# Re-timing the slot tables of the input projection, convolution and first SiLU across TensorE and ScalarE in the mixing phase

A Trainium2 kernel in raw Bass, reviewed for correctness before it was run.

## The reference

~~~python
import numpy as np
import jax
import jax.numpy as jnp
def _softmax(x, axis=-1):
    return jax.nn.softmax(x, axis=axis)
def _gelu(x):
    return jax.nn.gelu(x, approximate=True)
def _silu(x):
    return jax.nn.silu(x)
def _sigmoid(x):
    return jax.nn.sigmoid(x)
def _layernorm(x, axis=-1, eps=1e-05):
    m = jnp.mean(x, axis=axis, keepdims=True)
    v = jnp.var(x, axis=axis, keepdims=True)
    return (x - m) / jnp.sqrt(v + eps)
def _scatter_add(tgt, idx, src, axis=0):
    return tgt.at[idx].add(src)
def _segment_sum(src, seg, n):
    return jax.ops.segment_sum(src, seg, n)
kernel_name = 'mk_cond_seq_d2_seqx_r2_47a4c6'
def setup_inputs(seed: int=0):
    np.random.seed(seed)
    _w = jnp.asarray
    def _rec_inputs():
        import jax
        import jax.numpy as jnp
        _rk = jax.random.key(seed)
        x = -0.0003929 + 0.9999 * jax.random.normal(jax.random.fold_in(_rk, 1), (8, 512, 512), jnp.float32)
        _lenS = 512 - jax.random.randint(jax.random.fold_in(_rk, 7), (8,), 0, max(1, 512 // 4) + 1, jnp.int32)
        _lenS2 = 512 - jax.random.randint(jax.random.fold_in(_rk, 8), (8,), 0, max(1, 512 // 4) + 1, jnp.int32)
        cond_2048 = 0.00782532 + 1.00527 * jax.random.normal(jax.random.fold_in(_rk, 11), (8, 1024), jnp.float32)
        _validS = jnp.arange(512)[None, :] < _lenS[:, None]
        _validS2 = jnp.arange(512)[None, :] < _lenS2[:, None]
        _causal = jnp.tril(jnp.ones((512, 512), dtype=bool))
        mask_BxS_ik0 = jnp.where(jnp.broadcast_to(_validS[:, :], (8, 512)), 0, 1).astype(jnp.int32)
        return (x, cond_2048, mask_BxS_ik0)
    x, cond_2048, mask_BxS_ik0 = _rec_inputs()
    def _L0_cond_setup():
        import jax, jax.numpy as jnp
        import numpy as np
        H = 16
        LN_EPS = 1e-05
        def _layernorm(x, scale, bias):
            mu = jnp.mean(x, axis=-1, keepdims=True)
            var = jnp.var(x, axis=-1, keepdims=True)
            return (x - mu) * jax.lax.rsqrt(var + LN_EPS) * scale + bias
        key = jax.random.key(seed)
        ks = jax.random.split(key, 8)
        B, T, D, E = (4, 2048, 512, 1024)
        s = 0.02
        return {'x': jax.random.normal(ks[0], (B, T, D), jnp.float32), 'emb': jax.random.normal(ks[1], (B, E), jnp.float32), 'src_mask': jax.random.randint(ks[2], (B, T), 0, 2).astype(jnp.int32), 'norm_scale': jnp.ones((D,), jnp.float32), 'norm_bias': jnp.zeros((D,), jnp.float32), 'Wq': jax.random.normal(ks[3], (D, D), jnp.float32) * s, 'bq': jnp.zeros((D,), jnp.float32), 'Wk': jax.random.normal(ks[4], (D, D), jnp.float32) * s, 'bk': jnp.zeros((D,), jnp.float32), 'Wv': jax.random.normal(ks[5], (D, D), jnp.float32) * s, 'bv': jnp.zeros((D,), jnp.float32), 'film_emb_W': jax.random.normal(ks[6], (E, 2 * D), jnp.float32) * s, 'film_emb_b': jnp.zeros((2 * D,), jnp.float32), 'film_norm_scale': jnp.ones((D,), jnp.float32), 'film_norm_bias': jnp.zeros((D,), jnp.float32), 'film_out_W': jax.random.normal(ks[7], (D, D), jnp.float32) * s, 'film_out_b': jnp.zeros((D,), jnp.float32)}
    _L0_cond_all = _L0_cond_setup()
    _L0_cond_in = {k: v for k, v in _L0_cond_all.items() if k in ('norm_scale', 'norm_bias', 'Wq', 'bq', 'Wk', 'bk', 'Wv', 'bv', 'film_emb_W', 'film_emb_b', 'film_norm_scale', 'film_norm_bias', 'film_out_W', 'film_out_b')}
    del _L0_cond_all
    def _L1_cond_setup():
        import jax, jax.numpy as jnp
        import numpy as np
        D = 512
        H = 8
        DI = 1024
        DT_RANK = 64
        N = 16
        K = 4
        EPS = 1e-05
        def _ln(x, g, b):
            mu = jnp.mean(x, axis=-1, keepdims=True)
            var = jnp.mean(jnp.square(x - mu), axis=-1, keepdims=True)
            return (x - mu) * jax.lax.rsqrt(var + EPS) * g + b
        def _attention(xm, Wqkv, bqkv, Wproj, bproj):
            b, s, d = xm.shape
            hd = d // H
            qkv = (xm @ Wqkv + bqkv).reshape(b, s, 3, H, hd)
            q = jnp.transpose(qkv[:, :, 0], (0, 2, 1, 3))
            k = jnp.transpose(qkv[:, :, 1], (0, 2, 1, 3))
            v = jnp.transpose(qkv[:, :, 2], (0, 2, 1, 3))
            att = jax.nn.softmax(jnp.einsum('bhqd,bhkd->bhqk', q * hd ** (-0.5), k), axis=-1)
            out = jnp.einsum('bhqk,bhkd->bhqd', att, v)
            out = jnp.transpose(out, (0, 2, 1, 3)).reshape(b, s, d)
            return out @ Wproj + bproj
        def _mamba(xm, W_in, W_conv, b_conv, W_x, W_dt, b_dt, A_log, D_param, W_out):
            b, s, _ = xm.shape
            xz = xm @ W_in
            xr, z = jnp.split(xz, 2, axis=-1)
            xt = jnp.transpose(xr, (0, 2, 1))
            xt = jax.lax.conv_general_dilated(xt, W_conv, window_strides=(1,), padding=[(K - 1, 0)], dimension_numbers=('NCH', 'OIH', 'NCH'), feature_group_count=DI)
            xt = xt + b_conv[None, :, None]
            u = jax.nn.silu(jnp.transpose(xt, (0, 2, 1)))
            x_dbl = u @ W_x
            dt, Bm, Cm = jnp.split(x_dbl, [DT_RANK, DT_RANK + N], axis=-1)
            delta = jax.nn.softplus(dt @ W_dt + b_dt)
            A = -jnp.exp(A_log)
            def step(h, inp):
                d_t, B_t, C_t, u_t = inp
                dA = jnp.exp(d_t[:, :, None] * A[None])
                h = dA * h + (d_t * u_t)[:, :, None] * B_t[:, None, :]
                y = jnp.sum(h * C_t[:, None, :], axis=-1)
                return (h, y)
            xs = (jnp.transpose(delta, (1, 0, 2)), jnp.transpose(Bm, (1, 0, 2)), jnp.transpose(Cm, (1, 0, 2)), jnp.transpose(u, (1, 0, 2)))
            h0 = jnp.zeros((b, DI, N), xm.dtype)
            _, ys = jax.lax.scan(step, h0, xs)
            y = jnp.transpose(ys, (1, 0, 2)) + u * D_param
            y = y * jax.nn.silu(z)
            return y @ W_out
        key = jax.random.key(seed)
        ks = jax.random.split(key, 20)
        w = lambda k, shp, s=0.02: jax.random.normal(k, shp, dtype=jnp.float32) * s
        inp = {'x': jax.random.normal(ks[0], (4, 512, D), dtype=jnp.float32), 'c': jax.random.normal(ks[1], (4, 2 * D), dtype=jnp.float32), 'ln1_g': jnp.ones((D,), jnp.float32), 'ln1_b': jnp.zeros((D,), jnp.float32), 'Wqkv': w(ks[2], (D, 3 * D)), 'bqkv': jnp.zeros((3 * D,), jnp.float32), 'Wproj': w(ks[3], (D, D)), 'bproj': jnp.zeros((D,), jnp.float32), 'W_ada': w(ks[4], (2 * D, 3 * D)), 'b_ada': jnp.zeros((3 * D,), jnp.float32), 'W_in': w(ks[5], (D, 2 * DI)), 'W_conv': w(ks[6], (DI, 1, K), 0.2), 'b_conv': jnp.zeros((DI,), jnp.float32), 'W_x': w(ks[7], (DI, DT_RANK + 2 * N)), 'W_dt': w(ks[8], (DT_RANK, DI), 0.1), 'b_dt': jnp.full((DI,), -4.0, jnp.float32), 'A_log': jnp.broadcast_to(jnp.log(jnp.arange(1, N + 1, dtype=jnp.float32)), (DI, N)).copy(), 'D_param': jnp.ones((DI,), jnp.float32), 'W_out': w(ks[9], (DI, D)), 'ln2_g': jnp.ones((2 * D,), jnp.float32), 'ln2_b': jnp.zeros((2 * D,), jnp.float32), 'W_full': w(ks[10], (2 * D, D)), 'b_full': jnp.zeros((D,), jnp.float32)}
        return inp
    _L1_cond_all = _L1_cond_setup()
    _L1_cond_in = {k: v for k, v in _L1_cond_all.items() if k in ('ln1_g', 'ln1_b', 'Wqkv', 'bqkv', 'Wproj', 'bproj', 'W_ada', 'b_ada', 'W_in', 'W_conv', 'b_conv', 'W_x', 'W_dt', 'b_dt', 'A_log', 'D_param', 'W_out', 'ln2_g', 'ln2_b', 'W_full', 'b_full')}
    del _L1_cond_all
    return {'x': x, 'cond_2048': cond_2048, 'mask_BxS_ik0': mask_BxS_ik0, 'L0_cond_norm_scale': _L0_cond_in['norm_scale'], 'L0_cond_norm_bias': _L0_cond_in['norm_bias'], 'L0_cond_Wq': _L0_cond_in['Wq'], 'L0_cond_bq': _L0_cond_in['bq'], 'L0_cond_Wk': _L0_cond_in['Wk'], 'L0_cond_bk': _L0_cond_in['bk'], 'L0_cond_Wv': _L0_cond_in['Wv'], 'L0_cond_bv': _L0_cond_in['bv'], 'L0_cond_film_emb_W': _L0_cond_in['film_emb_W'], 'L0_cond_film_emb_b': _L0_cond_in['film_emb_b'], 'L0_cond_film_norm_scale': _L0_cond_in['film_norm_scale'], 'L0_cond_film_norm_bias': _L0_cond_in['film_norm_bias'], 'L0_cond_film_out_W': _L0_cond_in['film_out_W'], 'L0_cond_film_out_b': _L0_cond_in['film_out_b'], 'L1_cond_ln1_g': _L1_cond_in['ln1_g'], 'L1_cond_ln1_b': _L1_cond_in['ln1_b'], 'L1_cond_Wqkv': _L1_cond_in['Wqkv'], 'L1_cond_bqkv': _L1_cond_in['bqkv'], 'L1_cond_Wproj': _L1_cond_in['Wproj'], 'L1_cond_bproj': _L1_cond_in['bproj'], 'L1_cond_W_ada': _L1_cond_in['W_ada'], 'L1_cond_b_ada': _L1_cond_in['b_ada'], 'L1_cond_W_in': _L1_cond_in['W_in'], 'L1_cond_W_conv': _L1_cond_in['W_conv'], 'L1_cond_b_conv': _L1_cond_in['b_conv'], 'L1_cond_W_x': _L1_cond_in['W_x'], 'L1_cond_W_dt': _L1_cond_in['W_dt'], 'L1_cond_b_dt': _L1_cond_in['b_dt'], 'L1_cond_A_log': _L1_cond_in['A_log'], 'L1_cond_D_param': _L1_cond_in['D_param'], 'L1_cond_W_out': _L1_cond_in['W_out'], 'L1_cond_ln2_g': _L1_cond_in['ln2_g'], 'L1_cond_ln2_b': _L1_cond_in['ln2_b'], 'L1_cond_W_full': _L1_cond_in['W_full'], 'L1_cond_b_full': _L1_cond_in['b_full']}
def reference(x, cond_2048, mask_BxS_ik0, L0_cond_norm_scale, L0_cond_norm_bias, L0_cond_Wq, L0_cond_bq, L0_cond_Wk, L0_cond_bk, L0_cond_Wv, L0_cond_bv, L0_cond_film_emb_W, L0_cond_film_emb_b, L0_cond_film_norm_scale, L0_cond_film_norm_bias, L0_cond_film_out_W, L0_cond_film_out_b, L1_cond_ln1_g, L1_cond_ln1_b, L1_cond_Wqkv, L1_cond_bqkv, L1_cond_Wproj, L1_cond_bproj, L1_cond_W_ada, L1_cond_b_ada, L1_cond_W_in, L1_cond_W_conv, L1_cond_b_conv, L1_cond_W_x, L1_cond_W_dt, L1_cond_b_dt, L1_cond_A_log, L1_cond_D_param, L1_cond_W_out, L1_cond_ln2_g, L1_cond_ln2_b, L1_cond_W_full, L1_cond_b_full):
    import jax
    import jax.numpy as jnp
    def _L0_cond_ref(x, emb, src_mask, norm_scale, norm_bias, Wq, bq, Wk, bk, Wv, bv, film_emb_W, film_emb_b, film_norm_scale, film_norm_bias, film_out_W, film_out_b):
        import jax, jax.numpy as jnp
        import numpy as np
        H = 16
        LN_EPS = 1e-05
        def _layernorm(x, scale, bias):
            mu = jnp.mean(x, axis=-1, keepdims=True)
            var = jnp.var(x, axis=-1, keepdims=True)
            return (x - mu) * jax.lax.rsqrt(var + LN_EPS) * scale + bias
        B, T, D = x.shape
        dh = D // H
        xn = _layernorm(x, norm_scale, norm_bias)
        q = xn @ Wq + bq
        k = xn @ Wk + bk
        v = xn @ Wv + bv
        mask = (src_mask == 1)[:, :, None]
        k = jnp.where(mask, -jnp.inf, k)
        v = jnp.where(mask, 0.0, v)
        q = q.reshape(B, T, H, dh).transpose(0, 2, 1, 3)
        k = k.reshape(B, T, H, dh).transpose(0, 2, 1, 3)
        v = v.reshape(B, T, H, dh).transpose(0, 2, 1, 3)
        q = jax.nn.softmax(q, axis=-1)
        k = jax.nn.softmax(k, axis=2)
        attn = jnp.einsum('bhse,bhsd->bhed', k, v)
        y = jnp.einsum('bhtd,bhed->bhte', q, attn)
        y = y.transpose(0, 2, 1, 3).reshape(B, T, D)
        emb_out = jax.nn.silu(emb) @ film_emb_W + film_emb_b
        scale, shift = jnp.split(emb_out, 2, axis=-1)
        h = _layernorm(y, film_norm_scale, film_norm_bias) * (1.0 + scale[:, None, :]) + shift[:, None, :]
        h = jax.nn.silu(h) @ film_out_W + film_out_b
        return x + h
    def _L1_cond_ref(x, c, ln1_g, ln1_b, Wqkv, bqkv, Wproj, bproj, W_ada, b_ada, W_in, W_conv, b_conv, W_x, W_dt, b_dt, A_log, D_param, W_out, ln2_g, ln2_b, W_full, b_full):
        import jax, jax.numpy as jnp
        import numpy as np
        D = 512
        H = 8
        DI = 1024
        DT_RANK = 64
        N = 16
        K = 4
        EPS = 1e-05
        def _ln(x, g, b):
            mu = jnp.mean(x, axis=-1, keepdims=True)
            var = jnp.mean(jnp.square(x - mu), axis=-1, keepdims=True)
            return (x - mu) * jax.lax.rsqrt(var + EPS) * g + b
        def _attention(xm, Wqkv, bqkv, Wproj, bproj):
            b, s, d = xm.shape
            hd = d // H
            qkv = (xm @ Wqkv + bqkv).reshape(b, s, 3, H, hd)
            q = jnp.transpose(qkv[:, :, 0], (0, 2, 1, 3))
            k = jnp.transpose(qkv[:, :, 1], (0, 2, 1, 3))
            v = jnp.transpose(qkv[:, :, 2], (0, 2, 1, 3))
            att = jax.nn.softmax(jnp.einsum('bhqd,bhkd->bhqk', q * hd ** (-0.5), k), axis=-1)
            out = jnp.einsum('bhqk,bhkd->bhqd', att, v)
            out = jnp.transpose(out, (0, 2, 1, 3)).reshape(b, s, d)
            return out @ Wproj + bproj
        def _mamba(xm, W_in, W_conv, b_conv, W_x, W_dt, b_dt, A_log, D_param, W_out):
            b, s, _ = xm.shape
            xz = xm @ W_in
            xr, z = jnp.split(xz, 2, axis=-1)
            xt = jnp.transpose(xr, (0, 2, 1))
            xt = jax.lax.conv_general_dilated(xt, W_conv, window_strides=(1,), padding=[(K - 1, 0)], dimension_numbers=('NCH', 'OIH', 'NCH'), feature_group_count=DI)
            xt = xt + b_conv[None, :, None]
            u = jax.nn.silu(jnp.transpose(xt, (0, 2, 1)))
            x_dbl = u @ W_x
            dt, Bm, Cm = jnp.split(x_dbl, [DT_RANK, DT_RANK + N], axis=-1)
            delta = jax.nn.softplus(dt @ W_dt + b_dt)
            A = -jnp.exp(A_log)
            def step(h, inp):
                d_t, B_t, C_t, u_t = inp
                dA = jnp.exp(d_t[:, :, None] * A[None])
                h = dA * h + (d_t * u_t)[:, :, None] * B_t[:, None, :]
                y = jnp.sum(h * C_t[:, None, :], axis=-1)
                return (h, y)
            xs = (jnp.transpose(delta, (1, 0, 2)), jnp.transpose(Bm, (1, 0, 2)), jnp.transpose(Cm, (1, 0, 2)), jnp.transpose(u, (1, 0, 2)))
            h0 = jnp.zeros((b, DI, N), xm.dtype)
            _, ys = jax.lax.scan(step, h0, xs)
            y = jnp.transpose(ys, (1, 0, 2)) + u * D_param
            y = y * jax.nn.silu(z)
            return y @ W_out
        ada = jax.nn.silu(c) @ W_ada + b_ada
        shift, scale, gate = jnp.split(ada, 3, axis=1)
        xn = _ln(x, ln1_g, ln1_b)
        xm = xn * (1.0 + scale[:, None, :]) + shift[:, None, :]
        attn_out = _attention(xm, Wqkv, bqkv, Wproj, bproj)
        ssm_out = _mamba(xm, W_in, W_conv, b_conv, W_x, W_dt, b_dt, A_log, D_param, W_out)
        combined = jnp.concatenate([ssm_out, attn_out], axis=-1)
        full = jax.nn.silu(_ln(combined, ln2_g, ln2_b) @ W_full + b_full)
        return x + gate[:, None, :] * full
    x = _L0_cond_ref(x, cond_2048, mask_BxS_ik0, L0_cond_norm_scale, L0_cond_norm_bias, L0_cond_Wq, L0_cond_bq, L0_cond_Wk, L0_cond_bk, L0_cond_Wv, L0_cond_bv, L0_cond_film_emb_W, L0_cond_film_emb_b, L0_cond_film_norm_scale, L0_cond_film_norm_bias, L0_cond_film_out_W, L0_cond_film_out_b)
    x = _L1_cond_ref(x, cond_2048, L1_cond_ln1_g, L1_cond_ln1_b, L1_cond_Wqkv, L1_cond_bqkv, L1_cond_Wproj, L1_cond_bproj, L1_cond_W_ada, L1_cond_b_ada, L1_cond_W_in, L1_cond_W_conv, L1_cond_b_conv, L1_cond_W_x, L1_cond_W_dt, L1_cond_b_dt, L1_cond_A_log, L1_cond_D_param, L1_cond_W_out, L1_cond_ln2_g, L1_cond_ln2_b, L1_cond_W_full, L1_cond_b_full)
    return x
_drawn_inputs = setup_inputs
def setup_inputs(seed=0):
    import zlib
    import numpy as np
    out = dict(_drawn_inputs(seed))
    spreads = {'L0_cond_norm_scale': (1.0, 0.2),
     'L0_cond_norm_bias': (0.0, 0.1),
     'L0_cond_bq': (0.0, 0.268),
     'L0_cond_bk': (0.0, 2.0),
     'L0_cond_bv': (0.0, 0.1),
     'L0_cond_film_emb_b': (0.0, 0.1),
     'L0_cond_film_norm_scale': (1.0, 0.2),
     'L0_cond_film_norm_bias': (0.0, 0.273),
     'L0_cond_film_out_b': (0.0, 0.1),
     'L1_cond_ln1_g': (1.0, 0.6),
     'L1_cond_ln1_b': (0.0, 0.379),
     'L1_cond_bqkv': (0.0, 2.0),
     'L1_cond_bproj': (0.0, 2.0),
     'L1_cond_b_ada': (0.0, 0.1),
     'L1_cond_b_conv': (0.0, 0.8),
     'L1_cond_b_dt': (-4.0, 0.6),
     'L1_cond_D_param': (1.0, 0.6),
     'L1_cond_ln2_g': (1.0, 0.578),
     'L1_cond_ln2_b': (0.0, 0.636),
     'L1_cond_b_full': (0.0, 0.36)}
    factors = {'L1_cond_W_conv': 2.846,
     'L1_cond_W_x': 8.0,
     'L1_cond_W_dt': 8.0,
     'L1_cond_A_log': 8.0,
     'L1_cond_Wqkv': 8.0,
     'L1_cond_Wproj': 8.0}
    for name, (base, spread) in spreads.items():
        noise = np.random.default_rng([zlib.crc32(name.encode()), seed]).standard_normal(out[name].shape)
        drawn = base * np.exp(spread * noise) if base else spread * noise
        out[name] = jnp.asarray(drawn.astype(out[name].dtype))
    for name, factor in factors.items():
        out[name] = (out[name] * factor).astype(out[name].dtype)
    return out
~~~

## The kernel before

This version passed the check below.

Parts that the change does not touch are left out, as marked.

~~~python
from contextlib import ExitStack
import numpy as np
import concourse.bass as bass
from concourse import mybir
ALU = mybir.AluOpType
ACT = mybir.ActivationFunctionType
F32 = mybir.dt.float32
I32 = mybir.dt.int32
AX = mybir.AxisListType.X
P = 128
B, T, D, E = 8, 512, 512, 1024
TT, DC, EC = T // P, D // P, E // P
H0, DH0 = 16, 32
H1, DH1 = 8, 64
DI, N, RANK, TAPS = 1024, 16, 64, 4
IC = DI // P
XD = RANK + 2 * N
EPS = 1e-5
EXP_AND_LN = "natural_log_exp_and_others"
LN_NEAR_1 = "natural_log"
MASKED = -float(2 ** 100)
VECTORS = [
# ... lines 23 to 28 left out
COL, NCOL = {}, 0
# ... lines 30 to 33 left out
NCUR = VALID + TT
# ... lines 35 to 64 left out
def build(nc, a, out):
    ctx = ExitStack()
    with ctx:
        def sem(name, c=ctx):
            return c.enter_context(nc.semaphore(name))
        def sb(name, shape, dt=F32, c=ctx):
            return c.enter_context(nc.sbuf_tensor(name, shape, dt))
        x1_d = nc.dram_tensor("x1_d", (B, T, D), F32, kind="Internal").ap()
        xm_d = nc.dram_tensor("xm_d", (B, P, DC, T), F32, kind="Internal").ap()
        attn_d = nc.dram_tensor("attn_d", (B, T, D), F32, kind="Internal").ap()
        gate_d = nc.dram_tensor("gate_d", (B, D), F32, kind="Internal").ap()
        b_d = nc.dram_tensor("b_d", (B, N, T), F32, kind="Internal").ap()
        diag_d = nc.dram_tensor("diag_d", (2, P, IC // 2, TAPS, P), F32, kind="Internal").ap()
        space = ctx.enter_context(nc.psum_tensor("bank", [P, 8, 512], F32))
# ... lines 79 to 106 left out
        with early:
            X = sb("X", [P, TT, D], c=early)
# ... lines 109 to 111 left out
def setup(nc, a, bank, ident, cols, bq8, aneg, convw, per_batch, gate_d, diag_d, X, load, arrived):
    ctx = ExitStack()
    with ctx:
        def sem(name):
            return ctx.enter_context(nc.semaphore(name))
        def sb(name, shape, dt=F32):
            return ctx.enter_context(nc.sbuf_tensor(name, shape, dt))
# ... lines 119 to 241 left out
def attend(nc, a, bank, ident, cols, col, bq8, per_batch, x1_d, xm_d, attn_d, X, W, load, load_wide, arrived):
    ctx = ExitStack()
    with ctx:
        def sem(name):
            return ctx.enter_context(nc.semaphore(name))
        def sb(name, shape, dt=F32):
            return ctx.enter_context(nc.sbuf_tensor(name, shape, dt))
        wqkv, wproj = W["L1_cond_Wqkv"], W["L1_cond_Wproj"]
        bias = {k: sb(f"bias_{k}", [P, D]) for k in ("q", "v", "film", "proj")}
        H = sb("H", [P, TT, D])
        NT = sb("NT", [P, DC, T])
        KT = sb("KT", [P, DC, T])
        Q = sb("Q", [P, TT, D])
        QT = KT
        V = sb("V", [P, TT, D])
        ATT = sb("ATT", [P, DC, P])
# ... lines 258 to 263 left out
        XM = sb("XM", [P, DC, T])
        Q2, K2 = sb("Q2", [P, DC, T]), sb("K2", [P, DC, T])
        V2 = sb("V2", [P, TT, D])
        PR = sb("PR", [P, 2, 2, TT, T])
        PT = sb("PT", [P, 2, 2, T])
        nsmax, rsum, rrec = (sb(k, [P, 2, TT, 2]) for k in ("nsmax", "rsum", "rrec"))
        OUT = PR[:, 0, 0]
# ... lines 271 to 289 left out
        PAIRS = H1 // 2
# ... lines 291 to 293 left out
        O_V, O_PV, O_P = 0, TT, TT + PAIRS
# ... lines 295 to 299 left out
        SLOTS = 1 + H1 * TT
# ... lines 301 to 588 left out
                            if n is not None:
                                l0(n, 2 + (hp * TT + k) * 2)
                    for t in range(TT):
                        dve.wait_ge(o_full, b * 2 * TT + TT + t + 1)
                        nc.vector.tensor_tensor(OUT[:, t, :], vp_bank[t % 2][:], bias["proj"][:], ALU.add).then_inc(o_done, 1)
                dve.wait_ge(bias_in, 4 * 16)
                dve.wait_ge(blocks_done, P // DH0)
                l0_begin(0)
                l0_alone(l0, 0)
                for b in range(B - 1):
                    l1(b, b + 1)
                l1(B - 1, None)
            @block.tensor
            def _(pe):
                def turn(dst, src, c):
                    for t in range(TT):
                        last = nc.tensor.transpose(dst[:, t * P:(t + 1) * P], src[:, t, c * P:(c + 1) * P], ident[:])
                    return last
                def product(dst, lhs, rhs):
                    for c in range(DC):
                        last = nc.tensor.matmul(dst[:], lhs(c), rhs(c), start=(c == 0), stop=(c == DC - 1))
                    return last
                def l0(n, g):
                    def m1_free(i):
                        pe.wait_ge(m1_done, n * M1 + max(i - 1, 0))
                    def turns(i):
                        pe.wait_ge(t1_done, n * T1 + i)
                    def t1_free(i):
                        pe.wait_ge(t1_done, n * T1 + max(i - 1, 0))
                    if S_TURN_X <= g < S_TURN_X + DC:
                        if g == S_TURN_X:
                            pe.wait_ge(xhat, n * TT + TT)
                        t1_free(T1_X + g - S_TURN_X)
                        turn(turn_bank[(g - S_TURN_X) % 2], H, g - S_TURN_X).then_inc(t1_full, 1)
                    if S_E <= g < S_E + TT:
                        t = g - S_E
                        if t == 0:
                            pe.wait_ge(knorm, n * DC + DC)
                        t1_free(T1_E + t)
                        for c in range(DC):
                            last = nc.tensor.transpose(turn_bank[t % 2][:, c * P:(c + 1) * P], KT[:, c, t * P:(t + 1) * P], ident[:])
                        last.then_inc(t1_full, 1)
                    if S_K <= g < S_K + DC:
                        c = g - S_K
                        if c == 0:
                            turns(T1_X + DC)
                        m1_free(M1_K + c)
                        product(m1_bank[c % 2], lambda k: W["L0_cond_Wk"][:, k, c * P:(c + 1) * P], lambda k: NT[:, k, :]).then_inc(m1_full, 1)
                    for s, i, w in ((S_Q, M1_Q, "L0_cond_Wq"), (S_V, M1_V, "L0_cond_Wv")):
                        if s <= g < s + TT:
                            t = g - s
                            m1_free(i + t)
                            product(m1_bank[t % 2], lambda k: NT[:, k, t * P:(t + 1) * P], lambda k: W[w][:, k, :]).then_inc(m1_full, 1)
                    if S_TURN_Q <= g < S_TURN_Q + DC // 2:
                        for c in range(2 * (g - S_TURN_Q), 2 * (g - S_TURN_Q) + 2):
                            if c == 0:
                                pe.wait_ge(qexp, n * TT + TT)
                            t1_free(T1_Q + c)
                            turn(turn_bank[c % 2], Q, c).then_inc(t1_full, 1)
                    if g == S_ATT:
                        turns(T1_Q + DC)
                        pe.wait_ge(m1_done, n * M1 + M1_ATT)
                        for c in range(DC):
                            f = slice(c * P, (c + 1) * P)
                            for s in range(TT):
                                last = nc.tensor.matmul(m1_bank[0][:, f], V[:, s, f], H[:, s, f], start=(s == 0), stop=(s == TT - 1))
                        last.then_inc(m1_full, 1)
                    if S_Y <= g < S_Y + TT // 2:
                        if g == S_Y:
                            pe.wait_ge(m1_done, n * M1 + M1_ATT + 1)
                        for t in range(2 * (g - S_Y), 2 * (g - S_Y) + 2):
                            m1_free(M1_Y + t)
                            for c in range(DC):
                                last = nc.tensor.matmul(m1_bank[(t + 1) % 2][:, c * P:(c + 1) * P], QT[:, c, t * P:(t + 1) * P],
                                                        ATT[:, c, :], start=True, stop=True)
                            last.then_inc(m1_full, 1)
                    if g == S_TURN_Y:
                        pe.wait_ge(yhat, n * TT + TT)
                        for c in range(DC):
                            t1_free(T1_Y + c)
                            turn(turn_bank[c % 2], H, c).then_inc(t1_full, 1)
                    if S_F <= g < S_F + TT:
                        t = g - S_F
                        if t == 0:
                            turns(T1_Y + DC)
                        m1_free(M1_F + t)
                        product(m1_bank[(t + 1) % 2], lambda k: NT[:, k, t * P:(t + 1) * P], lambda k: W["L0_cond_film_out_W"][:, k, :]).then_inc(m1_full, 1)
                    if S_TURN_X1 <= g < S_TURN_X1 + DC // 2:
                        if g == S_TURN_X1:
                            pe.wait_ge(x1hat, n * TT + TT)
                        for c in range(2 * (g - S_TURN_X1), 2 * (g - S_TURN_X1) + 2):
                            t1_free(T1_X1 + c)
                            turn(turn_bank[c % 2], H, c).then_inc(t1_full, 1)
                def l1(b, n):
                    pe.wait_ge(t1_done, (b + 1) * T1)
                    pe.wait_ge(o_done, b * O)
                    for i in range(2 * DC):
                        pe.wait_ge(t2_done, b * T2 + max(i - 1, 0))
                        product(qk_bank[i % 2], lambda k: wqkv[:, k, i * P:(i + 1) * P], lambda k: XM[:, k, :]).then_inc(t2_full, 1)
                    def scores(hp, t):
                        pe.wait_ge(pexp, b * SC + (hp * TT + t) * 2)
                        for e in range(2):
                            s = slice(e * DH1, e * DH1 + DH1)
                            nc.tensor.matmul(sc_bank[e][:], Q2[s, hp, t * P:(t + 1) * P], K2[s, hp, :],
                                             start=True, stop=True).then_inc(sc_full, 1)
                    def turns(hp, k, e):
                        pe.wait_ge(pnorm, b * SC + (hp + 1) * 2 * TT)
                        pe.wait_ge(pt_done, b * PTN + (hp * TT + k) * 2 + e)
                        for t in range(TT):
                            last = nc.tensor.transpose(pt_bank[:, t * P:(t + 1) * P], PR[:, hp % 2, e, t, k * P:(k + 1) * P], ident[:])
                        last.then_inc(pt_full, 1)
                    def weighted(hp, k):
                        pe.wait_ge(pt_done, b * PTN + (hp * TT + k + 1) * 2)
                        if k == 0:
                            pe.wait_ge(o_done, b * O + O_PV + hp)
                        for e in range(2):
                            f = slice((2 * hp + e) * DH1, (2 * hp + e + 1) * DH1)
                            last = nc.tensor.matmul(o_bank[e * DH1:(e + 1) * DH1, :], V2[:, k, f], PT[:, k % 2, e, :],
                                                    start=(k == 0), stop=(k == TT - 1))
                        last.then_inc(pv_done, 1)
                    pe.wait_ge(t2_done, (b + 1) * T2)
                    for t in range(TT):
                        scores(0, t)
                        pe.wait_ge(o_done, b * O + O_V + max(t - 1, 0))
                        product(vp_bank[t % 2], lambda k: XM[:, k, t * P:(t + 1) * P], lambda k: wqkv[:, k, 2 * D:3 * D]).then_inc(o_full, 1)
                    if n is not None:
                        l0(n, 0)
                    pe.wait_ge(o_done, b * O + O_V + TT)
                    for hp in range(PAIRS):
                        for k in range(TT):
                            if hp + 1 < PAIRS:
                                scores(hp + 1, k)
                            turns(hp, k, 0)
                            if n is not None:
                                l0(n, 1 + (hp * TT + k) * 2)
                            turns(hp, k, 1)
                            if hp or k:
                                weighted(*((hp, k - 1) if k else (hp - 1, TT - 1)))
                            if n is not None:
                                l0(n, 2 + (hp * TT + k) * 2)
                    weighted(PAIRS - 1, TT - 1)
                    pe.wait_ge(o_done, b * O + O_P)
                    for t in range(TT):
                        pe.wait_ge(o_done, b * O + O_P + max(t - 1, 0))
                        product(vp_bank[t % 2], lambda k: Q2[:, k, t * P:(t + 1) * P], lambda k: wproj[:, k, :]).then_inc(o_full, 1)
                pe.wait_ge(blocks_done, P // DH0)
                for name in ("L0_cond_Wk", "L0_cond_Wq", "L0_cond_Wv", "L0_cond_film_out_W"):
                    pe.wait_ge(arrived[name], 16)
                l0_alone(l0, 0)
                for name in ("L1_cond_Wqkv", "L1_cond_Wproj"):
                    pe.wait_ge(arrived[name], 16)
                for b in range(B - 1):
                    l1(b, b + 1)
                l1(B - 1, None)
def mix(nc, a, out, space, bank, ident, col, aneg, convw, x1_d, xm_d, attn_d, gate_d, b_d, diag_d, wide, load_wide, arrived):
    ctx = ExitStack()
    with ctx:
        def sem(name):
            return ctx.enter_context(nc.semaphore(name))
        def sb(name, shape, dt=F32):
            return ctx.enter_context(nc.sbuf_tensor(name, shape, dt))
        HC, UC = IC // 2, IC // 4
        UNITS, SLOTS, DEEP = 2 * N, 2 * N, 6
        TURNED, ADDED = (N + 1) * TT, (N - 1) * TT
        w_x = sb("w_x", [P, IC, XD])
        w_dt = sb("w_dt", [RANK, DI])
        bias_full = sb("bias_full", [P, D])
        gate = sb("gate", [P, D])
        XM = sb("XM2", [P, DC, T])
        U = sb("U", [P, IC, T])
        G = sb("G", [P, IC, T])
        ZS = sb("ZS", [P, 3, HC, T])
        delta = sb("delta", [P, IC, T])
        DU = sb("DU", [P, IC, T])
        brep = sb("brep", [P, 3, T])
        HS = sb("HS", [P, DEEP, UC, T])
        acc = sb("acc", [P, TT, HC * P])
        comb = sb("comb", [P, TT, 2 * D])
        e_abs = sb("e_abs", [P, HC, T])
        xdbl = sb("xdbl", [XD, T])
        C = sb("C", [P, 2, TT, N])
        stats = sb("stats2", [P, TT, 2, 6])
        mv, rs, rt, veps = sb("mv2", [P, TT, 2]), sb("rs2", [P, TT]), sb("rt2", [P, TT]), sb("veps2", [P, TT])
        nmr, minus1, spare = sb("nmr", [P, TT]), sb("minus1", [P, 1]), sb("spare2", [P, 1])
        small_in, bias_in, gate_in, xm_in = sem("small_in"), sem("b_full_in"), sem("gate_in"), sem("xm_in")
        attn_in, x1_in, out_done = ([sem(f"{k}{i}") for i in range(TT)] for k in ("attn_in", "x1_in", "out_done"))
        brep_in = [sem(f"brep_in{i}") for i in range(3)]
        b_out = sem("b_out")
        u_done, diag_in, pads_zero = sem("u_done"), [sem(f"diag_in{q}") for q in range(2)], sem("pads_zero")
        sp_abs, sp_exp, sp_w, sp_w1, sp_ln = sem("sp_abs"), sem("sp_exp"), sem("sp_w"), sem("sp_w1"), sem("sp_ln")
        corr_w, corr_done, delta_done, du_done = sem("corr_w"), sem("corr_done"), sem("delta_done"), sem("du_done")
        zeroed, ud_done, z_done = sem("zeroed"), sem("ud_done"), sem("z_done")
        dA_done, scanned, dbu_done = sem("dA_done"), sem("scanned"), sem("dbu_done")
        yt_full, sum_begun, acc_done, tot_done, g_done = sem("yt_full"), sem("sum_begun"), sem("acc_done"), sem("tot_done"), sem("g_done")
        ln_var, ln_ln, ln_r0, ln_done, chat = sem("ln2_var"), sem("ln2_ln"), sem("ln2_r0"), sem("ln2_done"), sem("chat")
        silu_done, gate_done, out_ready = sem("silu2_done"), sem("gate_done"), sem("out_ready")
        own_tail = sem("tail_dve")
        dA = space[:, 0:4, :].rearrange("p (s i) t -> p s i t", s=2)
        y_bank = bank[4:6]
        PE_XR = {0: 0, 1: 1, 2: 2, 4: 3, 5: 4, 6: 5, 8: 6, 9: 7}
        PE_CV = {1: 0, 2: 1, 3: 2, 5: 3, 6: 4, 7: 5, 9: 6, 10: 7}
        PE_Z = {10: 0, 11: 1, 14: 2, 20: 3, 22: 4, 23: 5, 25: 6, 26: 7}
        PE_XD = {12: 0, 13: 1}
        PE_DT1, PE_C = {15: 0, 16: 1, 18: 2, 19: 3}, 17
        PE_DT0 = {3: 4, 4: 5, 7: 6, 9: 7}
        PE_O = {1: (0, 0), 2: (0, 1), 5: (1, 0), 6: (1, 1), 14: (2, 0), 15: (2, 1), 20: (3, 0), 21: (3, 1)}
        PE_CT = {10: (0, 0), 11: (0, 1), 16: (1, 0), 17: (1, 1), 22: (2, 0), 23: (2, 1), 27: (3, 0), 28: (3, 1)}
        PE_F = {12: (0, 0), 13: (0, 1), 18: (1, 0), 19: (1, 1), 24: (2, 0), 25: (2, 1), 29: (3, 0), 30: (3, 1)}
        ACT_XR = {0: 0, 1: 1, 2: 2, 4: 3, 5: 4, 6: 5, 8: 6, 9: 7}
        ACT_CV = {1: 0, 2: 1, 3: 2, 5: 3, 6: 4, 7: 5, 9: 6, 10: 7}
        ACT_UD = {6: (4, 5), 7: (6, 7)}
        ACT_SILU_U = {9: (0, 1, 2, 3), 13: (4, 5, 6, 7)}
        ACT_Z = {12: 0, 14: 1, 16: 2, 23: 3, 25: 4, 26: 5, 28: 6, 29: 7}
        ACT_A1, ACT_LN1 = {17: 0, 18: 1, 21: 2, 22: 3}, {20: (0, 1), 24: (2, 3)}
        ACT_A0, ACT_LN0 = {6: 4, 7: 5, 10: 6, 11: 7}, {8: (4, 5), 14: (6, 7)}
        ACT_SILU_Z = {3: (0, 1, 2, 3), 16: (4, 5, 6, 7)}
        ACT_O = {5: 0, 9: 1, 18: 2, 24: 3}
        ACT_LN = {7: 0, 11: 1, 20: 2, 26: 3}
        ACT_NORM = {9: 0, 13: 1, 22: 2, 27: 3}
        ACT_CT = {12: (0, 0), 13: (0, 1), 18: (1, 0), 19: (1, 1), 24: (2, 0), 25: (2, 1), 29: (3, 0), 30: (3, 1)}
        ACT_OUT = {36: (0, 1, 2, 3)}
        DVE_XD, DVE_C = 14, 18
        DVE_STATS = {4: 0, 8: 1, 17: 2, 23: 3}
        DVE_NEWTON = {6: 0, 10: 1, 19: 2, 25: 3}
        DVE_F = {14: 0, 20: 1, 26: 2, 31: 3}
        POOL_CORR1, POOL_DELTA1 = {20: 0, 22: 1, 24: 2, 26: 3}, {21: 0, 23: 1, 25: 2, 27: 3}
        POOL_CORR0, POOL_DELTA0 = {9: 4, 11: 5, 15: 6, 17: 7}, {10: 4, 12: 5, 16: 6, 18: 7}
        POOL_OUT = {37: 0, 38: 1, 39: 2, 40: 3}
        SP_B, SP_OUT, SP_ATTN, SP_GATE, SP_XM = 16, 13, {11: 0, 12: 1, 14: 2, 16: 3}, 10, 1
        SP_X1 = {13: 0, 19: 1, 25: 2, 30: 3}
        SP_STORE = {38: 0, 39: 1, 40: 2, 41: 3}
        SP_XR, SP_Z, SP_D0, SP_D1, POOL_PADS = 24, 2, 19, 1, 19
        LAST = max(SP_STORE) + 1
        def front_uses(n, s):
            return ([((n, f"cv{PE_CV.get(s)}"), "act")] * (s in PE_CV) + [((n, f"xr{PE_XR.get(s)}"), "act")] * (s in PE_XR) + [((n, f"z{PE_Z.get(s)}"), "act")] * (s in PE_Z)
                    + [((n, "xd"), "dve")] * (PE_XD.get(s) == 0) + [((n, f"dt{PE_DT1.get(s)}"), "act")] * (s in PE_DT1)
                    + [((n, "C"), "dve")] * (s == PE_C))
        def tail_uses(p, s):
            return ([((p, f"o{t}"), "act") for t, k in [PE_O.get(s, (0, 1))] if k == 0]
                    + [((p, f"c{t}{'ab'[k]}"), "act") for t, k in [PE_CT.get(s, (0, 2))] if k < 2]
                    + [((p, f"f{t}"), "dve") for t, k in [PE_F.get(s, (0, 1))] if k == 0])
        def dt_uses(b, s):
            return [((b, f"dt{PE_DT0.get(s)}"), "act")] * (s in PE_DT0)
        order = [use for s in range(SLOTS) for use in front_uses(0, s)]
        for b in range(B):
            for s in range(SLOTS):
                order += (tail_uses(b - 1, s) if b else []) + dt_uses(b, s)
            for s in range(SLOTS):
                order += front_uses(b + 1, s) if b + 1 < B else []
        order += [use for s in range(SLOTS) for use in tail_uses(B - 1, s)]
        ring = Ring(bank[6:8], sem("ring_full"), {"act": sem("ring_act"), "dve": sem("ring_dve")}, order)
        def after(eng, s, value):
            if value > 0:
                eng.wait_ge(s, value)
        def place(u):
            return u // UNITS, u % UNITS // 2, u % 2
        def chunks(j, s):
            c = j % 2 * HC + s * UC
            return slice(c, c + UC)
        e_flat = e_abs[:].rearrange("p c t -> p (c t)")
        LONG = T + TAPS - 1
        def stage(c):
            return e_flat[:, c % 3 * LONG:(c % 3 + 1) * LONG]
        def diag(n, c):
            return ZS[:, (2 * n + c // HC) % 3, c % HC, :].rearrange("p (k m) -> p k m", m=P)
        def zs(n, c):
            return ZS[:, (2 * n + c // HC) % 3, c % HC, :]
        def w1(n, c):
            return ZS[:, (2 * n + 1 + c // HC) % 3, c % HC, :]
        with nc.Block() as block:
            @block.sync
            def _(sp):
                def load_xm(n):
                    sp.dma_start(XM[:], xm_d[n]).then_inc(xm_in, 16)
                def store_b(n):
                    sp.wait_ge(*ring.done(n, "xd"))
                    sp.dma_start(b_d[n], xdbl[RANK:RANK + N, :]).then_inc(b_out, 16)
                def load_row(m):
                    b, n = m // (2 * N), m % N
                    if m >= 2 * N * B:
                        return
                    if m % (2 * N) == 0:
                        sp.wait_ge(b_out, (b + 1) * 16)
                    after(sp, dbu_done, 2 * (m - 2))
                    sp.dma_start(brep[:, m % 3, :], b_d[b, n:n + 1, :].to_broadcast([P, T])).then_inc(brep_in[m % 3], 16)
                def weights(name, *key):
                    sp.wait_ge(ring.full, ring.at(*key))
                    load_wide(sp, name)
                def load_attn(p, t):
                    after(sp, out_ready, (p - 1) * TT + t + 1)
                    sp.dma_start(comb[:, t, D:2 * D], attn_d[p, t * P:(t + 1) * P, :]).then_inc(attn_in[t], 16)
                def load_diag(n, q):
                    if q == 0:
                        after(sp, corr_done, n * IC)
                    else:
                        after(sp, g_done, (2 * n - 1) * HC)
                    sp.dma_start(ZS[:, (2 * n + q) % 3], diag_d[q].rearrange("p c k m -> p c (k m)")).then_inc(diag_in[q], 16)
                def load_gate(p):
                    after(sp, out_ready, p * TT)
                    sp.dma_start(gate[:], gate_d[p:p + 1, :].to_broadcast([P, D])).then_inc(gate_in, 16)
                def front(n, s):
                    if s == SP_B:
                        store_b(n)
                def tail(p, s):
                    if s in SP_X1:
                        t = SP_X1[s]
                        sp.wait_ge(ring.full, ring.at(p, f"c{t}b"))
                        sp.dma_start(comb[:, t, D:2 * D], x1_d[p, t * P:(t + 1) * P, :]).then_inc(x1_in[t], 16)
                    if s in SP_STORE:
                        t = SP_STORE[s]
                        sp.wait_ge(out_ready, p * TT + t + 1)
                        sp.dma_start(out[p, t * P:(t + 1) * P, :], comb[:, t, 0:D]).then_inc(out_done[t], 16)
                def half0(b, p):
                    for s in range(SLOTS):
                        if s % 2 == 0:
                            load_row(b * 2 * N + s // 2 + 4)
                        if b and s == 0:
                            weights("full", b, "z7")
                        if b + 1 < B and s == SP_D0:
                            load_diag(b + 1, 0)
                        if b + 1 < B and s == SP_XM:
                            sp.wait_ge(ring.full, ring.at(b, "z7"))
                            load_xm(b + 1)
                        if p is not None:
                            tail(p, s)
                            if b + 1 < B and s == SP_XR:
                                weights("xr", p, "o3")
                def half1(b, n, p):
                    for s in range(SLOTS):
                        if s % 2 == 0:
                            load_row((b * 2 + 1) * N + s // 2 + 4)
                        if n is not None:
                            front(n, s)
                            if s == SP_D1:
                                load_diag(n, 1)
                            if s == SP_OUT:
                                weights("out", n, "xr7")
                            if p is not None and s == SP_Z:
                                weights("z", p, "f3")
                        if p is not None:
                            tail(p, s + SLOTS)
                        if s == SP_GATE:
                            load_gate(b)
                        if s in SP_ATTN:
                            load_attn(b, SP_ATTN[s])
                load_xm(0)
                load_diag(0, 0)
                load_diag(0, 1)
                sp.dma_start(w_x[:], a["L1_cond_W_x"].rearrange("(c p) n -> p c n", p=P)).then_inc(small_in, 16)
                sp.dma_start(w_dt[:], a["L1_cond_W_dt"]).then_inc(small_in, 16)
                sp.dma_start(bias_full[:], a["L1_cond_b_full"].rearrange("(o n) -> o n", o=1).to_broadcast([P, D])).then_inc(bias_in, 16)
                store_b(0)
                for m in range(4):
                    load_row(m)
                half0(0, None)
                for b in range(B - 1):
                    half1(b, b + 1, b - 1 if b else None)
                    half0(b + 1, b)
                half1(B - 1, None, B - 2)
                for s in range(LAST):
                    tail(B - 1, s)
                for t in range(TT):
                    sp.wait_ge(out_done[t], B * 16)
            @block.gpsimd
            def _(pool):
                def dbu(u):
                    if u >= 2 * B * UNITS:
                        return
                    j, n, s = place(u)
                    m = j * N + n
                    if u >= DEEP:
                        k, i, _ = place(u - DEEP)
                        pool.wait_ge(yt_full, k * TURNED + (i + 1) * TT)
                    if n == 0:
                        pool.wait_ge(du_done, j * HC + s * UC + UC)
                    if s == 0:
                        pool.wait_ge(brep_in[m % 3], (m // 3 + 1) * 16)
                    nc.gpsimd.tensor_tensor(HS[:, u % DEEP], DU[:, chunks(j, s), :], brep[:, m % 3, :].unsqueeze(1).to_broadcast([P, UC, T]),
                                            ALU.mult).then_inc(dbu_done, 1)
                def correct(n, c):
                    i = n * IC + c
                    pool.wait_ge(sp_w1, i + 1)
                    nc.gpsimd.tensor_tensor(w1(n, c), w1(n, c), e_abs[:, c % HC, :], ALU.subtract).then_inc(corr_w, 1)
                    pool.wait_ge(sp_ln, i + 1)
                    pool.wait_ge(corr_w, i + 1)
                    nc.gpsimd.tensor_tensor(DU[:, c, :], DU[:, c, :], w1(n, c), ALU.subtract).then_inc(corr_done, 1)
                def finish_delta(n, c):
                    i = n * IC + c
                    pool.wait_ge(corr_done, i + 1)
                    pool.wait_ge(*ring.done(n, f"dt{c}"))
                    nc.gpsimd.tensor_tensor(delta[:, c, :], DU[:, c, :], delta[:, c, :], ALU.add).then_inc(delta_done, 1)
                    pool.wait_ge(delta_done, i + 1)
                    pool.wait_ge(u_done, i + 1)
                    nc.gpsimd.tensor_tensor(DU[:, c, :], delta[:, c, :], U[:, c, :], ALU.mult).then_inc(du_done, 1)
                def front(n, s):
                    if s in POOL_CORR1:
                        correct(n, POOL_CORR1[s])
                    if s in POOL_DELTA1:
                        finish_delta(n, POOL_DELTA1[s])
                def pads(n):
                    pool.wait_ge(corr_done, n * IC)
                    nc.gpsimd.memset(e_flat[:, 0:3 * LONG].rearrange("p (i t) -> p i t", t=LONG)[:, :, 0:TAPS - 1], 0.0).then_inc(pads_zero, 1)
                def tail(p, s):
                    if s in POOL_OUT:
                        t = POOL_OUT[s]
                        pool.wait_ge(gate_in, (p + 1) * 16)
                        pool.wait_ge(silu_done, p * TT + t + 1)
                        nc.gpsimd.tensor_tensor(comb[:, t, 0:D], comb[:, t, 0:D], gate[:], ALU.mult).then_inc(gate_done, 1)
                        pool.wait_ge(gate_done, p * TT + t + 1)
                        pool.wait_ge(x1_in[t], (p + 1) * 16)
                        nc.gpsimd.tensor_tensor(comb[:, t, 0:D], comb[:, t, 0:D], comb[:, t, D:2 * D], ALU.add).then_inc(out_ready, 1)
                def half0(b, p):
# ... lines 1001 to 1030 left out
            def _(act):
# ... lines 1032 to 1080 left out
                def front(n, s):
                    if s in ACT_SILU_U:
                        for c in ACT_SILU_U[s]:
                            act.wait_ge(*ring.done(n, f"cv{c}"))
                            nc.scalar.activation(U[:, c, :], U[:, c, :], ACT.Silu).then_inc(u_done, 1)
                        act.preload_act_table_set(EXP_AND_LN)
                    if s in ACT_CV:
                        c = ACT_CV[s]
                        act.wait_ge(ring.full, ring.at(n, f"cv{c}"))
                        after(act, du_done, (n - 1) * IC + c + 1)
# ... lines 1091 to 1094 left out
                        nc.scalar.activation(U[:, c, :], ring.bank(n, f"cv{c}")[:], ACT.Identity, bias=col("L1_cond_b_conv", c)).then_inc(
                            ring.emptied["act"], 1)
                    if s in ACT_XR:
                        c = ACT_XR[s]
                        act.wait_ge(ring.full, ring.at(n, f"xr{c}"))
                        if c == 0:
# ... lines 1101 to 1287 left out
            def _(pe):
# ... lines 1289 to 1315 left out
                def front(n, s):
                    if s in PE_CV:
                        c = PE_CV[s]
                        if c % HC == 0:
                            pe.wait_ge(diag_in[c // HC], (n + 1) * 16)
# ... lines 1321 to 1427 left out
_INS = ["x", "cond_2048", "mask_BxS_ik0"] + ["L0_cond_" + k for k in (
# ... lines 1429 to 1431 left out
def kernel(**inputs):
# ... lines 1433 to 1438 left out
    for name in _INS:
        v = _np.ascontiguousarray(inputs[name])
        arrays[f"in_{name}"] = v
        aps[name] = nc.dram_tensor(f"in_{name}", v.shape, _mybir.dt.from_np(v.dtype), kind="ExternalInput").ap()
    out = nc.dram_tensor("out", (B, T, D), F32, kind="ExternalOutput").ap()
# ... lines 1444 to 1447 left out
~~~

## The change

The mixing phase runs each batch's front stage from slot tables: TensorE fills a two-bank PSUM ring and ScalarE empties it. The change moves each convolution product one slot later on TensorE and moves ScalarE's evacuations of the projection and the convolution later as well. Each consumer then sits at least one slot behind its producer, so neither engine should stall on the other inside a slot. The first group of SiLUs on `U` moves from slot 9 to slot 10 to suit.

~~~diff
--- before.py
+++ after.py
@@ -785,20 +785,20 @@
         own_tail = sem("tail_dve")
         dA = space[:, 0:4, :].rearrange("p (s i) t -> p s i t", s=2)
         y_bank = bank[4:6]
         PE_XR = {0: 0, 1: 1, 2: 2, 4: 3, 5: 4, 6: 5, 8: 6, 9: 7}
-        PE_CV = {1: 0, 2: 1, 3: 2, 5: 3, 6: 4, 7: 5, 9: 6, 10: 7}
+        PE_CV = {2: 0, 3: 1, 4: 2, 6: 3, 7: 4, 8: 5, 10: 6, 11: 7}
         PE_Z = {10: 0, 11: 1, 14: 2, 20: 3, 22: 4, 23: 5, 25: 6, 26: 7}
         PE_XD = {12: 0, 13: 1}
         PE_DT1, PE_C = {15: 0, 16: 1, 18: 2, 19: 3}, 17
         PE_DT0 = {3: 4, 4: 5, 7: 6, 9: 7}
         PE_O = {1: (0, 0), 2: (0, 1), 5: (1, 0), 6: (1, 1), 14: (2, 0), 15: (2, 1), 20: (3, 0), 21: (3, 1)}
         PE_CT = {10: (0, 0), 11: (0, 1), 16: (1, 0), 17: (1, 1), 22: (2, 0), 23: (2, 1), 27: (3, 0), 28: (3, 1)}
         PE_F = {12: (0, 0), 13: (0, 1), 18: (1, 0), 19: (1, 1), 24: (2, 0), 25: (2, 1), 29: (3, 0), 30: (3, 1)}
-        ACT_XR = {0: 0, 1: 1, 2: 2, 4: 3, 5: 4, 6: 5, 8: 6, 9: 7}
-        ACT_CV = {1: 0, 2: 1, 3: 2, 5: 3, 6: 4, 7: 5, 9: 6, 10: 7}
+        ACT_XR = {1: 0, 2: 1, 3: 2, 5: 3, 6: 4, 7: 5, 9: 6, 10: 7}
+        ACT_CV = {3: 0, 4: 1, 5: 2, 7: 3, 8: 4, 9: 5, 11: 6, 12: 7}
         ACT_UD = {6: (4, 5), 7: (6, 7)}
-        ACT_SILU_U = {9: (0, 1, 2, 3), 13: (4, 5, 6, 7)}
+        ACT_SILU_U = {10: (0,1,2,3), 13: (4,5,6,7)}
         ACT_Z = {12: 0, 14: 1, 16: 2, 23: 3, 25: 4, 26: 5, 28: 6, 29: 7}
         ACT_A1, ACT_LN1 = {17: 0, 18: 1, 21: 2, 22: 3}, {20: (0, 1), 24: (2, 3)}
         ACT_A0, ACT_LN0 = {6: 4, 7: 5, 10: 6, 11: 7}, {8: (4, 5), 14: (6, 7)}
         ACT_SILU_Z = {3: (0, 1, 2, 3), 16: (4, 5, 6, 7)}
~~~

## The check

The check is the build for the chip, then a run in the instruction-level simulator with its race detector on. The run must end, and the outputs must be finite and agree with the reference within bounds. The ways it can end:

A. it passes
B. a data race: two accesses to the same memory (SBUF, PSUM or DRAM) that nothing orders, a PSUM bank conflict among them
C. a semaphore race: a wait that different increments can meet, or an increment or clear that is not ordered with a wait and can change what the wait sees
D. deadlock or hang: instructions wait on each other for ever, whether the build finds the cycle, the simulator stops, or the run times out
E. NaN or inf turns up in an output or on the way
F. wrong values: finite, but they differ from the reference by more than the check allows
G. a read of memory that was never written or still holds another tile's data, or an access out of bounds
H. the build refuses the kernel: no space, an operand or instruction that the hardware rules do not allow, or a check of the builder such as low-precision accumulation
I. the chip stops the program with an error

## The review, before the run

The tables drive one shared resource, `ring = Ring(bank[6:8], ...)`. It has two PSUM banks, one `ring.full` count, and one emptied count per reader engine. The body of `Ring` is not shown. Its use implies that use k sits in bank k % 2, and that a fill waits for the emptied count of use k-2. That count is a position among the reader's own uses in `order`, so each reader must empty its uses exactly in the order in which `order` lists them.

**Ring order after the change (n = 0).** `front_uses` emits cv, xr, z, xd, dt, C within a slot:
- The first uses are xr0, xr1, cv0, xr2, cv1, cv2, xr3, xr4, cv3, xr5, cv4, cv5, xr6, xr7, at indices 0 to 13.
- Slot 10 gives cv6 (14) and z0 (15), because `PE_CV` has 10: 6 and `PE_Z` has 10: 0.
- Slot 11 gives cv7 (16) and z1 (17). Slot 12 gives xd (18).

**ScalarE order.** `front` tests `ACT_SILU_U`, then `ACT_CV`, then `ACT_XR`. The z branch is not visible and is taken to come after these.
- Slots 1 to 10 empty xr0 through xr7 in ring order, which is safe.
- Slot 11 empties cv6. Slot 12 empties cv7 and then z0 (`ACT_CV` 12: 7, `ACT_Z` 12: 0). Slot 14 empties z1.

ScalarE therefore empties cv6, cv7, z0, while the ring counts cv6, z0, cv7. In the old tables cv7 shared slot 10 with z0 and was listed before it, and ScalarE took cv7 at slot 10 and z0 at slot 12. The two orders agreed.

**With numbers.**
- After cv6 the act count is 15. TensorE has already filled z0 in the odd bank.
- TensorE fills cv7 in the even bank once the count is 15, so nothing deadlocks.
- ScalarE waits `ring.full` >= 17 and empties cv7. The count becomes 16.
- z1 (index 17) reuses z0's bank and waits for z0's count, which is also 16. The cv7 evacuation satisfies that wait.
- TensorE may now write z1 into the odd bank while ScalarE's next instruction is still to read z0 from it. No other visible wait holds z1 until that read has finished.

This is an unordered PSUM write against a read on one bank. It arises in the first front and again for every later batch. The PSUM page of the Trainium skill says such an overlap of TensorE and ScalarE on one bank and quadrant is a collision, and that the hardware does not arbitrate. If z1 finished first, z0 would also take z1's values.

**Checked and found safe:**
- Staging: `stage(c)` has three buffers. In ring order xr3 follows cv0, xr4 cv1, xr5 cv2, xr6 cv3 and xr7 cv4, so each buffer has been read before reuse.
- `ACT_SILU_U` at slot 10 waits for cv0 to cv3, which are emptied by slot 7. The group at slot 13 waits for count 17, reached after z0.
- xd (18) waits for count 17, which is met after both cv7 and z0.
- `zs(n, 0)` overlays `diag(n, 0)`, but cv0 is long complete by then.
- `U` is overwritten later than before, still behind `after(act, du_done, ...)`.
- `weights("out", n, "xr7")` waits on `ring.full` by key, so it follows the new order.
- `e_abs` is reused from slot 17, after cv7 was emptied at slot 12.
- Increment totals are unchanged: the same uses, one increment each. Only the order differs.
- Shapes, dtypes and space are untouched.

**Least trusted place:** slots 10 to 12, where the moved cv6 and cv7 interleave with z0 and z1 in `PE_Z` but not in ScalarE's order. The doubt left is whether the hidden z branch runs ahead of cv, which would restore agreement, or whether `Ring` checks its consumers' order when built.

Chances: A 8%, B 80%, C 4%, D 3%, E 0.5%, F 2.5%, G 0.5%, H 1%, I 0.5%.

Forecast: B.

## The result

The version failed with a data race.

~~~text
PsumBankConflict: PSUM bank conflict (core 0): PE WRITE(bank) and the earlier Activation READ(bank) both use PSUM bank 7, partitions 0-31, and nothing orders them: the earlier instruction is Activation instruction #655 and engine PE is only synchronized with Activation instructions through #654. Two engines may not access one 2048-byte PSUM bank within the same 32-partition quadrant at the same time, reads included and whether or not their bytes overlap (here partitions 0-127 on Activation and 0-127 on PE): the bank is one single-ported RAM per partition and the hardware does not arbitrate. On trn2 the NEFF runs to completion and NRT reports TRAINIUM_NC_ERROR_TYPE_PSUM_COLLISION (NRT_EXEC_COMPLETED_WITH_ERR, code 1004), a colliding read can return corrupted data and a colliding Activation or DVE write is mostly dropped; measured for every pairing of a PE write, an Activation read or write and a DVE read or write in one block, clean across quadrants and across banks. Order the two with a semaphore wait, or put them on different banks. (neuron-cc's scheduler fences such pairs, in a pass concourse does not run; Tile serializes the accesses to each PSUM bank.)
Prior Instruction I-13177 : ACT Activation wait:S[ring_full]>=9 out=[dt.float32@ZS_set:[[6144, 128], [1, 512]]] in=[dt.float32@bank_set+3584:[[4096, 128], [1, 512]], 0, 1, 0] func=ActivationFunctionType.Identity  update:S[ring_act]++1
Current Instruction I-22029 :  PE Matmult wait:S[ring_act]>=16 out=[dt.float32@bank_set+3584:[[4096, 128], [1, 512]]] in=[dt.float32@XM2_set:[[2048, 128], [1, 512]], dt.float32@w_l0_set+4224:[[8192, 128], [1, 128]]] start_tensor_calc=True stop_tensor_calc=False tile_size=(128, 128) tile_position=(0, 0) 
~~~

## The repair

A later version passed the same check. Against the failing version:

~~~diff
--- before.py
+++ after.py
@@ -781,43 +781,43 @@
         dA_done, scanned, dbu_done = sem("dA_done"), sem("scanned"), sem("dbu_done")
         yt_full, sum_begun, acc_done, tot_done, g_done = sem("yt_full"), sem("sum_begun"), sem("acc_done"), sem("tot_done"), sem("g_done")
         ln_var, ln_ln, ln_r0, ln_done, chat = sem("ln2_var"), sem("ln2_ln"), sem("ln2_r0"), sem("ln2_done"), sem("chat")
         silu_done, gate_done, out_ready = sem("silu2_done"), sem("gate_done"), sem("out_ready")
         own_tail = sem("tail_dve")
         dA = space[:, 0:4, :].rearrange("p (s i) t -> p s i t", s=2)
         y_bank = bank[4:6]
         PE_XR = {0: 0, 1: 1, 2: 2, 4: 3, 5: 4, 6: 5, 8: 6, 9: 7}
         PE_CV = {2: 0, 3: 1, 4: 2, 6: 3, 7: 4, 8: 5, 10: 6, 11: 7}
-        PE_Z = {10: 0, 11: 1, 14: 2, 20: 3, 22: 4, 23: 5, 25: 6, 26: 7}
-        PE_XD = {12: 0, 13: 1}
-        PE_DT1, PE_C = {15: 0, 16: 1, 18: 2, 19: 3}, 17
+        PE_Z = {12: 0, 13: 1, 15: 2, 21: 3, 22: 4, 23: 5, 25: 6, 26: 7}
+        PE_XD = {13: 0, 14: 1}
+        PE_DT1, PE_C = {16: 0, 17: 1, 19: 2, 20: 3}, 18
         PE_DT0 = {3: 4, 4: 5, 7: 6, 9: 7}
         PE_O = {1: (0, 0), 2: (0, 1), 5: (1, 0), 6: (1, 1), 14: (2, 0), 15: (2, 1), 20: (3, 0), 21: (3, 1)}
         PE_CT = {10: (0, 0), 11: (0, 1), 16: (1, 0), 17: (1, 1), 22: (2, 0), 23: (2, 1), 27: (3, 0), 28: (3, 1)}
         PE_F = {12: (0, 0), 13: (0, 1), 18: (1, 0), 19: (1, 1), 24: (2, 0), 25: (2, 1), 29: (3, 0), 30: (3, 1)}
         ACT_XR = {1: 0, 2: 1, 3: 2, 5: 3, 6: 4, 7: 5, 9: 6, 10: 7}
         ACT_CV = {3: 0, 4: 1, 5: 2, 7: 3, 8: 4, 9: 5, 11: 6, 12: 7}
         ACT_UD = {6: (4, 5), 7: (6, 7)}
-        ACT_SILU_U = {10: (0,1,2,3), 13: (4,5,6,7)}
-        ACT_Z = {12: 0, 14: 1, 16: 2, 23: 3, 25: 4, 26: 5, 28: 6, 29: 7}
-        ACT_A1, ACT_LN1 = {17: 0, 18: 1, 21: 2, 22: 3}, {20: (0, 1), 24: (2, 3)}
+        ACT_SILU_U = {10: (0, 1, 2, 3), 13: (4, 5, 6, 7)}
+        ACT_Z = {14: 0, 15: 1, 17: 2, 24: 3, 25: 4, 26: 5, 28: 6, 29: 7}
+        ACT_A1, ACT_LN1 = {18: 0, 19: 1, 22: 2, 23: 3}, {21: (0, 1), 25: (2, 3)}
         ACT_A0, ACT_LN0 = {6: 4, 7: 5, 10: 6, 11: 7}, {8: (4, 5), 14: (6, 7)}
         ACT_SILU_Z = {3: (0, 1, 2, 3), 16: (4, 5, 6, 7)}
         ACT_O = {5: 0, 9: 1, 18: 2, 24: 3}
         ACT_LN = {7: 0, 11: 1, 20: 2, 26: 3}
         ACT_NORM = {9: 0, 13: 1, 22: 2, 27: 3}
         ACT_CT = {12: (0, 0), 13: (0, 1), 18: (1, 0), 19: (1, 1), 24: (2, 0), 25: (2, 1), 29: (3, 0), 30: (3, 1)}
         ACT_OUT = {36: (0, 1, 2, 3)}
-        DVE_XD, DVE_C = 14, 18
+        DVE_XD, DVE_C = 15, 19
         DVE_STATS = {4: 0, 8: 1, 17: 2, 23: 3}
         DVE_NEWTON = {6: 0, 10: 1, 19: 2, 25: 3}
         DVE_F = {14: 0, 20: 1, 26: 2, 31: 3}
-        POOL_CORR1, POOL_DELTA1 = {20: 0, 22: 1, 24: 2, 26: 3}, {21: 0, 23: 1, 25: 2, 27: 3}
+        POOL_CORR1, POOL_DELTA1 = {21: 0, 23: 1, 25: 2, 27: 3}, {22: 0, 24: 1, 26: 2, 28: 3}
         POOL_CORR0, POOL_DELTA0 = {9: 4, 11: 5, 15: 6, 17: 7}, {10: 4, 12: 5, 16: 6, 18: 7}
         POOL_OUT = {37: 0, 38: 1, 39: 2, 40: 3}
         SP_B, SP_OUT, SP_ATTN, SP_GATE, SP_XM = 16, 13, {11: 0, 12: 1, 14: 2, 16: 3}, 10, 1
         SP_X1 = {13: 0, 19: 1, 25: 2, 30: 3}
         SP_STORE = {38: 0, 39: 1, 40: 2, 41: 3}
         SP_XR, SP_Z, SP_D0, SP_D1, POOL_PADS = 24, 2, 19, 1, 19
         LAST = max(SP_STORE) + 1
         def front_uses(n, s):
             return ([((n, f"cv{PE_CV.get(s)}"), "act")] * (s in PE_CV) + [((n, f"xr{PE_XR.get(s)}"), "act")] * (s in PE_XR) + [((n, f"z{PE_Z.get(s)}"), "act")] * (s in PE_Z)
~~~

## Which parts matter

Each of these was run through the same check:

- only the part of the repair at lines 790 to 792 (from `PE_Z = {10: 0, 11: 1, 14: 2, 20: 3, 22: 4, 23: 5, 25: 6, 26: 7}`) of the failing version: passed the check
- only the part of the repair at lines 800 to 802 (from `ACT_SILU_U = {10: (0,1,2,3), 13: (4,5,6,7)}`) of the failing version: deadlocked ("DeadlockException: Deadlock detected! / simulate(): machine quiescent with 45 timeline(s) still parked — deadlock: /   core 0 I-10073: parked on SemWait { wait: SyncWait { sync_type: semaphore, id: 225, ant_name: Some("ring_dve"), wait_mode: sem_ge_imm, wait_value: Some(1), wait_reg: None }, receive_overhead_ns: 0 }")
- only the part of the repair at lines 810 to 810 (from `DVE_XD, DVE_C = 14, 18`) of the failing version: failed with a data race, as before
- only the part of the repair at lines 814 to 814 (from `POOL_CORR1, POOL_DELTA1 = {20: 0, 22: 1, 24: 2, 26: 3}, {21: 0, 23: 1,`) of the failing version: failed with a data race, as before

## Why

**The fault.** It lies where four tables meet:
- `PE_CV = {2: 0, 3: 1, 4: 2, 6: 3, 7: 4, 8: 5, 10: 6, 11: 7}`
- the unchanged `PE_Z = {10: 0, 11: 1, ...}`
- `ACT_CV = {... 11: 6, 12: 7}` beside `ACT_Z = {12: 0, 14: 1, ...}`

`front_uses` numbers the uses of the two-bank ring by TensorE slot, with cv before xr before z inside a slot. The fourteen uses xr0 to xr7 and cv0 to cv5 take indices 0 to 13. Then come cv6 (14), z0 (15), cv7 (16) and z1 (17). Odd indices use bank 7.

ScalarE empties in another order: cv6, then cv7, then z0. One counter, `ring_act`, stands for all of these evacuations, so its value names a use only while ScalarE follows ring order. z1 reuses z0's bank and waits for the 16th increment, which should be z0's. The 16th increment now comes from cv7.

**The message.** Each part fits this count.
- The Matmult waits `S[ring_act]>=16` and writes `bank_set+3584`. Since 3584 is 7 × 512, that is bank 7.
- The Activation reads the same bank with Identity into the start of `ZS`, which is `zs(0, 0)`, so it is z0 of the first front.
- PE is synchronised through Activation #654 and the read is #655. This fits cv7's evacuation followed by z0's.

The printed `S[ring_full]>=9` is not z0's own fill, which would be 16. Nine is cv3's position, so it is probably a guard on overwriting the first half of `diag`. That line is left out, and so is the body of `Ring`.

**The repair.** The run of lines 790 to 792 alone passed, so that part decides. With `PE_Z = {12: 0, 13: 1, ...}` the order becomes cv6 (14), cv7 (15), z0 (16), z1 (17), as ScalarE empties them. z1 in bank 7 still waits for 16, but its bank's previous holder is now cv7, whose evacuation is the 16th. This is a cure: the wait names the right event again. `PE_XD`, `PE_DT1` and `PE_C` move along, which keeps the later uses in the order they had in the first version. Whether `PE_Z` would suffice without them was not run.

**The other parts.** The `DVE_XD` and `POOL_CORR1` lines, each alone, left the race. They are not needed, and neither are the ScalarE lines 800 to 802.

Those ScalarE lines alone deadlock, by the same mismatch:
- `ACT_SILU_U` at slot 13 waits `ring.done(n, "cv7")`, which is count 17 in the failing ring order.
- ScalarE has then emptied only 16 uses. The 17th is z0, which `ACT_Z = {14: 0, ...}` puts later in ScalarE's own code, at slot 14.
- ScalarE therefore waits for itself. z0 is never read, so no race is reported first.
- The printed `ring_dve` wait for 1 is downstream. It fits `store_b(0)` on the sync engine: TensorE should stop earlier, at xd, whose fill waits for the same count 17. The message does not name the engine.

## On a chip

It can do harm on a chip: the Trainium skill's PSUM page reports that a TensorE write against a ScalarE read in one bank and quadrant, when they overlap in time, raises a collision (status 1004) and mostly returns wrong data. If z1's product landed before the read, z0 would silently take z1's values, which follows from the code. No chip run is shown, so how often the two overlap there is not settled.

## The review in hindsight

The review was right, and its numbers match the tool's. The deciding step was to build the ring order from `front_uses` and ScalarE's order from the `ACT_` tables, and to compare them: "ScalarE therefore empties cv6, cv7, z0, while the ring counts cv6, z0, cv7." From that it derived that z1 waits for 16 and that cv7's evacuation "satisfies that wait". The tool printed exactly `S[ring_act]>=16`, on bank 7.

It left two doubts open, the place of the hidden z branch and a possible order check in `Ring`. The run closed both: the build accepted the tables, and z0 was read after the 16th increment.

One item on its safe list deserved a remark. "The group at slot 13 waits for count 17, reached after z0" is correct for this version. It also shows a wait meant for cv7 being met by z0's increment. In this ring order that hangs once ScalarE takes z0 after that group, as the run of the ScalarE lines alone shows.

## What to carry to other kernels

Where one counter tracks the emptying of a shared buffer ring, a wait for count k is meant for one particular use and relies on the consumer emptying in the order in which the ring numbers its uses. When slot tables are shifted, list the producer's order and each consumer's order again over all tables that share the ring, the unedited ones included, and compare them entry by entry. The same mismatch can show up as a race or as an engine waiting for its own later increment, so moving the consumer alone need not repair it.
